# A change to a kernel

A Trainium2 kernel in raw Bass. Each change is traced through the code before it is run; then its result is given, and at the end why.

## The inputs

From the reference program:

~~~python
kernel_name = 'mk_adaln_d2_jaxref_r8_20d611'
~~~

The reference program's inputs, by name, type and shape:

~~~text
L0_attn_x: float32 [8, 256, 256]
L0_attn_Wq: float32 [256, 256]
L0_attn_Wk: float32 [256, 64]
L0_attn_Wv: float32 [256, 64]
L0_attn_Wo: float32 [256, 256]
L0_ffn_W1: float32 [1024, 256]
L0_ffn_W2: float32 [256, 1024]
L0_ffn_W3: float32 [1024, 256]
L0_c: float32 [8, 256]
L0_wmod: float32 [256, 1536]
L1_attn_Wq: float32 [256, 2048]
L1_attn_bq: float32 [2048]
L1_attn_Wk: float32 [256, 128]
L1_attn_bk: float32 [128]
L1_attn_Wv: float32 [256, 128]
L1_attn_bv: float32 [128]
L1_attn_Wo: float32 [2048, 256]
L1_attn_bo: float32 [256]
L1_ffn_gate_w: float32 [16, 256]
L1_ffn_w13: float32 [16, 352, 256]
L1_ffn_w2: float32 [16, 256, 176]
L1_ffn_sw13: float32 [704, 256]
L1_ffn_sw2: float32 [256, 352]
L1_c: float32 [8, 256]
L1_wmod: float32 [256, 1536]
~~~

## The kernel

This version passes the check below. Parts that the changes do not touch are left out, as marked.

~~~python
from contextlib import ExitStack
import concourse.bass as bass
from concourse import mybir
import numpy as np
F32 = mybir.dt.float32
F32R = mybir.dt.float32r
BF16 = mybir.dt.bfloat16
I32 = mybir.dt.int32
ALU = mybir.AluOpType
ACT = mybir.ActivationFunctionType
AX = mybir.AxisListType
P = 128
NB = 8
T = 256
D = 256
KC = D // P
TT = T // P
KV = 8
REP = 4
DH = 8
HID = 1024
HT = HID // P
EXP = 16
TOPK = 6
INNER = 176
SHARED = 2 * INNER
HALVES = 2 * EXP
SHH = 4
CHAIN_AT = 4
LATE_AT = 10
PROBS_AT = 8192
WIDE = 2 * INNER
WCOLS = WIDE + D
HK = INNER // 2
REGION = NB * T
NTOK = NB * T
PAIRS = NTOK * TOPK
NT = PAIRS // P + EXP
NSH = NB * TT * 2
NTT = NB * TT
SUMS = 3
C_IDX, C_W = D, D + 1
ROW = 288
XROWS = EXP * REGION + P
AROWS = NTOK + P
HEADS1 = 16
SC0 = DH ** -0.5
SC1 = 1.0 / 128
EPS = 1e-5
MASK = -1e38
# ... lines 51 to 57 stand in the diff
C_ID, C_HAD, C_MASK, C_COS, C_SIN = 0, P, 2 * P, 3 * P, 3 * P + T
C_ONES = C_SIN + T
C_ALL = C_ONES + 1
S_Q = C_ALL
S_K = S_Q + REP * 2 * P
S_ALL = S_K + 2 * 2 * P
def shape_constants():
    c = np.zeros((P, S_ALL), np.float32)
    c[:, C_ID:C_ID + P] = np.eye(P)
    had = np.ones((1, 1), np.float32)
    while had.shape[0] < P:
        had = np.block([[had, had], [had, -had]])
    c[:, C_HAD:C_HAD + P] = had
    t = np.arange(P)
    c[:, C_MASK:C_MASK + P] = np.where(t[None, :] > t[:, None], MASK, 0.0)
    theta = (1.0 / np.float32(10000.0) ** (np.arange(0, DH, 2, dtype=np.float32) / DH)).astype(np.float32)
    freqs = np.outer(np.arange(T, dtype=np.float32), theta).astype(np.float32)
    d = np.arange(P) % DH
    c[:, C_COS:C_COS + T] = np.cos(freqs).T[d % (DH // 2)]
    c[:, C_SIN:C_SIN + T] = np.sin(freqs).T[d % (DH // 2)] * np.where(d < DH // 2, -1.0, 1.0)[:, None]
    for g in range(4):
        for d in range(DH):
            for r in range(REP):
                row = 32 * g + DH * r + d
                q = S_Q + r * 2 * P + 32 * g + d
                c[row, q] = c[row, q + DH] = 1.0
                c[row, q + P + 2 * DH] = 1.0
            for h in range(2):
                row = 32 * h + DH * g + d
                k = S_K + h * 2 * P + 32 * g + d
                c[row, k] = c[row, k + 2 * DH] = 1.0
                c[row, k + P + DH] = 1.0
        c[32 * g + 3 * DH:32 * g + 3 * DH + 2, C_ONES] = 1.0
# ... lines 91 to 104 stand in the diff
    pad = np.zeros((P, ROW), np.float32)
    pad[:, C_IDX] = NTOK + t
    return b, f, pad
def spread(ap, axis, n):
    shape = list(ap.shape)
    shape[axis] = n
    return ap.to_broadcast(shape)
def wait(eng, sem, b, per, n):
    v = b * per + n
    if v > 0:
        eng.wait_ge(sem, v)
class Order:
    def __init__(self, sem):
        self.sem, self.n = sem, 0
    def __call__(self, eng, ins):
        self.n += 1
        ins.then_inc(self.sem, 1)
        eng.wait_ge(self.sem, self.n)
def a_bank(u):
    return 4 if u < NTT else u % 2
def g_bank(q):
    return 2 if q % 2 == 0 else 5
def h_bank(q):
    return 6 if q < NSH or q % 2 else 3
def y_bank(u):
    return 7 if u < NTT or u % 2 else 4
def tile_of(q):
    return q // 2 if q < NSH else q - NSH + NTT
def same_bank(q, bank):
    p = q - 1
    while p >= 0 and bank(p) != bank(q):
        p -= 1
    return p
def adaln_two_layers(nc, x, consts, routeb, routef, padrows, cT, wmod, wq, wk, wv, wo, w13, w2, wk1, wv1, bcol1, wo1,
                     bo1, gate, moe, gate_rows, hs, xs, acc, out):
    ctx = ExitStack()
    with ctx:
        def sb(name, shape, dt=F32):
            return ctx.enter_context(nc.sbuf_tensor(name, shape, dt))
# ... lines 144 to 153 left out
        WV1 = sb("wv1", [P, KC, P])
        BC1 = sb("bias_kv1", [P, 2])
        WO1 = sb("wo1_summed", [P, D])
        BO1 = sb("bo1", [P, D])
        GW = sb("gate_w", [P, KC, EXP])
        CT = sb("cond_T", [P, 2, KC, NB])
        CS = sb("cond_silu", [P, 2, KC, NB])
        MODC = sb("mod_cols", [P, 2, NB, 8])
        GB_ = [sb("gate_b_attn", [P, D]), sb("gate_b_ffn", [P, D])]
        LMX = sb("r_max", [P, TT])
        SE = sb("r_exp", [P, TT, EXP])
        ZZ = sb("r_sum", [P, TT])
        RZ = sb("r_rsum", [P, TT])
        S18 = sb("r_scores", [P, TT, EXP + 2])
        M8 = sb("r_top8", [P, TT, 8])
        RP = sb("r_replaced", [P, TT, EXP + 2])
        CW = sb("r_combine", [P, TT, EXP])
        WS = sb("r_wsum", [P, TT])
        SEL = sb("r_selected", [P, TT, EXP], BF16)
        PO = sb("r_place", [P, TT, EXP])
        MP = sb("r_places", [P, TT, 8])
        CNT = sb("r_counts", [P, NB + 1, EXP], BF16)
        SC = sb("r_selected_both", [P, EXP], BF16)
        IDB = sb("ident_bf16", [P, P], BF16)
        HALF = sb("minus_half", [P, TT])
        ST, MV, VE, RS = ([[sb(f"{n}{l}{w}", [P] + shape) for w in "af"] for l in range(2)] for n, shape in (
            ("bn", [TT, 6]), ("mv", [TT, 2]), ("ve", [TT]), ("rstd", [TT])))
        with nc.sbuf_tensor("tile_onehot", [P, NT, EXP], BF16) as OH, nc.sbuf_tensor("tile_y", [P, 4, D], F32) as YS, \
                nc.sbuf_tensor("tile_index", [P, NT], I32) as IX:
            OHT = YS[:, :, :].rearrange("p a d -> p (a d)").bitcast(BF16)[:, 0:NT * EXP].rearrange(
                "p (i e) -> p i e", e=EXP)
        XN = [sb("xn_attn", [P, TT, D]), sb("xn_ffn", [P, TT, D])]
        HTT = [sb("hT_attn", [P, KC, T]), sb("hT_ffn", [P, KC, T])]
        HFH = sb("hT_ffn_high", [P, KC, T], F32R)
        HFL = sb("hT_ffn_low", [P, KC, T], F32R)
# ... lines 189 to 195 stand in the diff
        TE = sb("tile_ends", [P, 4, EXP])
        TS = sb("tile_sums", [P, 4])
        def slot(j, per):
            def of(j):
                return 1 if j % 3 == 0 and j == per - 1 else j % 3
            before = j - 1
            while of(before % per) != of(j):
                before -= 1
            return of(j), before
        ACCR = aliased("acc_rows", [P, NB, SUMS, TT * D])
        WALL = aliased("moe_weights", [P, HALVES, 2, WCOLS], F32R)
        RAWS = [(0, SHH), (SHH, LATE_AT), (10, 14), (14, 18), (18, 22), (22, 26), (26, 30), (30, 32)]
        with ExitStack() as over:
            RAW = [over.enter_context(nc.sbuf_tensor(f"moe_raw{lo}", [P, hi - lo, 2, WCOLS], F32)) for lo, hi in RAWS]
        def raw_half(n):
            i = max(i for i, (lo, _) in enumerate(RAWS) if lo <= n)
            return RAW[i][:, n - RAWS[i][0], 1, :]
        WE = WALL[:, :, :, :].rearrange("p (e k) h c -> p e (k h c)", k=2)
        with ExitStack() as over:
            over.enter_context(nc.sbuf_tensor("chain_start", [P, CHAIN_AT * 2 * WCOLS], F32))
            def s1(name, shape, dt=F32):
                return over.enter_context(nc.sbuf_tensor(name, shape, dt))
            XN2 = s1("xn_1", [P, TT, D])
            HT2 = s1("hT_1", [P, KC, T])
            L1B = s1("attn1", [P, 3, T])
            HR = s1("token_rows", [P, 2, TT, ROW])
            GB2 = s1("gate_b_1", [P, D])
            SM = s1("softmax1", [P, 8])
        KT1, VT1, OT1 = L1B[:, 0, :], L1B[:, 1, :], L1B[:, 0, :]
        V1 = L1B[:, 2, :].rearrange("p (i d) -> p i d", i=TT)
        NM1, NMB1, DEN1, RDN1 = SM[:, 0:2], SM[:, 2:4], SM[:, 4:6], SM[:, 6:8]
        layer0 = ExitStack()
        SETUP = layer0.enter_context(nc.sbuf_tensor("setup_area", [P, 10 * 2 * WCOLS], F32))
        WMOD = SETUP[:, 0:6144].rearrange("p (l k n) -> p l k n", l=2, k=KC)
        WO1RAW = SETUP[:, 0:4096].rearrange("p (h d) -> p h d", h=HEADS1)
# ... lines 231 to 273 left out
        WKEEP = sb("moe_all", [P, HALVES, 2, WCOLS], F32R)
        XT = sb("tile_rows", [P, 4, ROW])
        YB = [sb(f"shared_y{i}", [P, D]) for i in range(2)]
        RFL = sb("route_tables", [P, F_ALL - F_ROW])
        CMP = YS[:, 0, :].rearrange("p (e f) -> p e f", e=EXP)
        CC = RFL[:, F_LT - F_ROW:F_LT - F_ROW + NT]
# ... lines 280 to 297 left out
        RANK = B_RT[:, 2 * EXP:4 * EXP]
# ... lines 299 to 319 left out
        (cs_ready, mod_ps, mod_sb, modT_ps, modc_ready, gr_ready, w2_ps, w2_ping, w2_done, w2_split, w13_split,
         wo1_done, wo1_ps, consts_ready, late_high, early_done) = (sem(n) for n in (
            "cond_ready", "mod_in_psum", "mod_in_sbuf", "modT_in_psum", "mod_cols_ready", "gate_rows_ready",
            "w2_in_psum", "w2_evacuated", "w2_ready", "w2_split", "w13_split", "wo1_ready", "wo1_in_psum", "consts_ready",
            "late_high", "early_done"))
        late_low = sem("late_low")
# ... lines 326 to 379 left out
        NLATE = HALVES - LATE_AT
        def late_at(q):
            n = q - 6
            return LATE_AT + n if 0 <= n < NLATE else None
        LAST_AT = [-4, -3, -2, -1, 0, 1, 7, 8, 9, 10]
# ... lines 385 to 387 left out
        def _(sp):
# ... lines 389 to 405 left out
            sp.dma_start(BO1[:, :], spread(bo1.rearrange("(a d) -> a d", a=1), 0, P)).then_inc(ld_rest, 16)
            sp.dma_start(GW[:, :, :], gate).then_inc(ld_rest, 16)
            sp.dma_start(TRI1[:, :], routeb.bitcast(BF16)).then_inc(ld_route, 16)
            sp.dma_start(RF[:, :], routef[:, 0:F_ROW]).then_inc(ld_route, 16)
# ... lines 410 to 414 left out
            def gate_row(layer, side, b):
# ... lines 416 to 418 left out
                sp.dma_start(to[:, :], spread(gate_rows[layer, b:b + 1, side, :], 0, P)).then_inc(n["gate_in"], 16)
# ... lines 420 to 423 left out
            def turn0(ia, jf, nxt):
# ... lines 425 to 428 left out
                if ia == 1:
# ... lines 430 to 432 left out
                    sp.dma_start(RAW[0][:, :, 1, :], moe[:, HALVES:HALVES + SHH, :]).then_inc(ld_early, 16)
# ... lines 434 to 453 left out
            sp.dma_start(RFL[:, :], routef[:, F_ROW:F_ALL]).then_inc(ld_route, 16)
# ... lines 455 to 498 left out
            for i in range(4, NT):
                load_tile(i)
                if i % 8 == 0 and i // 8 - 3 in range(NB):
# ... lines 502 to 504 left out
                    sp.dma_start(GBALL[:, b, :], spread(gate_rows[1, b:b + 1, 1, :], 0, P)).then_inc(gates_stored, 16)
            for h in range(SUMS):
                sp.wait_ge(added[h], 16 * len(range(h, NT, SUMS)))
# ... lines 508 to 516 left out
        def _(po):
            order = Order(pool_steps)
            order(po, po.memset(HALF[:, :], -0.5))
            def norm(layer, which, b):
# ... lines 521 to 523 left out
                wait(po, m["mv"], b, 1, 1)
                wait(po, m["xn"], b, 1, 0)
                order(po, po.tensor_scalar(ve[:, :], mv[:, :, 1], EPS, None, ALU.add))
                po.tensor_tensor(rs[:, :], ve[:, :], HALF[:, :], ALU.pow).then_inc(m["rstd"], 1)
            def low_tile(j, b, per, high, low):
                i, _ = slot(j, per)
                wait(po, s[high], b, per, j + 1)
                po.tensor_tensor(HL[i][:, :], HB[i][:, :], HH[i][:, :].bitcast(F32), ALU.subtract)\
                    .then_inc(s[low], 1)
            def setup_splits():
                po.wait_ge(w2_split, 1)
                po.tensor_tensor(W2LO[:, :, :], W2F[:, :, :], W2HI[:, :, :].bitcast(F32), ALU.subtract)\
                    .then_inc(w2_split, 1)
                po.wait_ge(w13_split, 1)
                po.tensor_tensor(W13L[:, :, :, :], W13RAW[:, :, :, :], W13H[:, :, :, :].bitcast(F32), ALU.subtract)\
                    .then_inc(w13_split, 1)
            def early(n):
                po.wait_ge(ld_early, 16)
                hi = WALL[:, n, 0, :]
                po.tensor_copy(hi, raw_half(n)).then_inc(early_done, 1)
                po.wait_ge(early_done, 2 * n + 1)
                po.tensor_tensor(WALL[:, n, 1, :], raw_half(n), hi.bitcast(F32), ALU.subtract).then_inc(early_done, 1)
            def send(b, k):
                par = b % 2
                po.wait_ge(s["placed"], b + 1)
                po.wait_ge(s["row_done"], b + 1)
                po.wait_ge(s["row_set"], b + 1)
                if b == 0:
                    po.wait_ge(rows_ready, 16 * (NB + 2 * SUMS))
                for tt in range(TT):
                    po.indirect_dma_start(xs[:, :], bass.IndirectOffsetOnAxis(ap=IDX[par][:, tt, k:k + 1], axis=0),
                                          HR[:, par, tt, :], None).then_inc(sent[par], 16)
            def turn0(ia, jf, nxt):
# ... lines 557 to 571 left out
                if 2 <= ia < 2 + SHH:
                    early(ia - 2)
                tile(3)
                def causal(g, part, count):
                    pr = PR[g % 4][:, 0:4 * T].rearrange("p (r t) -> p r t", r=REP)[:, :, 0:P] if part == 0 else \
                        PR[g % 4][:, 4 * T:6 * T].rearrange("p (r t) -> p r t", r=REP)
                    wait(po, s["exp_done"], ia, 2 * KV, count)
                    po.affine_select(out=pr, in_=pr, compare_op=ALU.is_ge, fill=0.0, base=0,
                                     pattern=[[0, REP], [1, P]], channel_multiplier=-1).then_inc(s["masked"], 1)
                for g in range(KV):
                    if g % 2 == 0:
                        causal(g, 0, 2 * g + 2)
                    else:
                        causal(g - 1, 1, 2 * g + 1)
                        causal(g, 1, 2 * g + 1)
                        causal(g, 0, 2 * g + 2)
                    if g == 0 and c1 is not None:
                        norm(1, "attn", c1)
                    if g in POOL0_CTX:
                        tile(POOL0_CTX[g])
                    if g == 2 and nxt is not None:
                        norm(0, "attn", nxt)
                if c2 is not None:
                    for k in range(3):
                        send(c2, k)
                tile(7)
            norm(0, "attn", 0)
            layer0_turns(turn0)
            norm(0, "ffn", NB - 1)
            norm(1, "ffn", B5)
            norm(1, "attn", A7)
            for i in range(3 * HT):
                if i % 3 == 2:
                    low_tile(i // 3, NB - 1, HT, "high", "low")
                if i in (5, 8, 11):
                    send(B5 - 1, 3 + (i - 5) // 3)
            norm(1, "ffn", A7)
            send(B5, 0)
            norm(1, "attn", B7)
            for k in range(1, TOPK):
                send(B5, k)
            for k in range(4):
                send(B6, k)
# ... lines 615 to 622 stand in the diff
                po.wait_ge(s["y1_done"], u + 1)
                if i == 0:
                    for par in range(2):
                        po.wait_ge(sh_stored[par], 16 * NTT // 2)
                if i >= SUMS:
                    po.wait_ge(added[i % SUMS], 16 * (i // SUMS))
                po.indirect_dma_start(acc[i % SUMS][:, :], bass.IndirectOffsetOnAxis(ap=IX[:, i:i + 1], axis=0),
                                      YS[:, i % 4, :], None, compute_op=ALU.add).then_inc(added[i % SUMS], 16)
        @block.scalar
        def _(act):
            act.dma_start(xs[EXP * REGION:XROWS, :], padrows).then_inc(rows_ready, 16)
            for h in range(SUMS):
                act.dma_start(acc[h][NTOK:AROWS, :], padrows[:, 0:D]).then_inc(rows_ready, 16)
            for h in range(1, SUMS):
                act.dma_start(acc[h][0:NTOK, :].rearrange("(n p) d -> p n d", p=P),
                              spread(padrows[:, 0:D].rearrange("p (a d) -> p a d", a=1), 1, NTT)).then_inc(rows_ready, 16)
            def init_rows(b):
                n = EXP // NB * REGION
                act.dma_start(xs[b * n:(b + 1) * n, :].rearrange("(n q r) c -> n q (r c)", q=16, r=8),
                              spread(padrows.rearrange("(a q r) c -> a q (r c)", a=1, q=16), 0, n // P)).then_inc(rows_ready, 16)
            act.wait_ge(ld_x, 32)
            nc.scalar.activation(CS[:, :, :, :], CT[:, :, :, :], ACT.Tanh, scale=0.5).then_inc(act_setup, 1)
            act.wait_ge(w2_ps, 1)
            nc.scalar.activation(W2PING.rearrange("p a d -> p (a d)"), PS[:, 4:8, :].rearrange("p b n -> p (b n)"),
                                 ACT.Copy, scale=1.0 / 64).then_inc(w2_ping, 1)
            def high_weights():
                act.wait_ge(ld_selqk, 16)
                nc.scalar.activation(SELQ[:, :, :, :], SELQK[:, 0:S_K - S_Q].rearrange("p (r h n) -> p r h n", r=REP, h=2),
                                     ACT.Copy)
                nc.scalar.activation(SELK[:, :, :, :], SELQK[:, S_K - S_Q:S_ALL - S_Q].rearrange("p (c h n) -> p c h n", c=2, h=2),
                                     ACT.Copy).then_inc(act_setup, 1)
                act.wait_ge(w2_done, 1)
                nc.scalar.activation(W2HI[:, :, :], W2F[:, :, :], ACT.Copy).then_inc(w2_split, 1)
            def split_hT(layer, b):
                m = L[layer]["ffn"]
                wait(act, m["hT"], b, 1, 1)
# ... lines 659 to 824 left out
            def tile_high(q):
# ... lines 826 to 828 left out
                nc.scalar.activation(HH[q % 3][0:HK, :], BK[h_bank(q)][0:HK, 0:T], ACT.Copy,
                                     scale=0.5 if q < NSH else 1.0).then_inc(s["high"], 1)
            def tile_y(u):
                q = 2 * u + 1 if u < NTT else u - NTT + NSH
# ... lines 833 to 843 left out
            def x_high(u):
                act.wait_ge(s["xT_ps"], u + 1)
                if u >= 2:
                    used = 2 * (u - 2) + 1 if u - 2 < NTT else u - 2 - NTT + NSH
                    act.wait_ge(s["gu_ps"], G0 + used + 1)
                nc.scalar.activation(HFH[:, u % 2, :], BK[a_bank(u)][:, 0:D], ACT.Copy).then_inc(s["x_high"], 1)
            def high_half(n):
                nc.scalar.activation(WALL[:, n, 0, :], raw_half(n), ACT.Copy).then_inc(late_high, 1)
# ... lines 852 to 862 left out
            for q in range(-2, NSH + NT + 1):
                if q == -1:
                    act.wait_ge(L[0]["ffn"]["x_done"], NB)
                if q + 2 < NSH and q % 2 == 0:
                    x_high((q + 2) // 2)
                if NSH <= q + 2 < NSH + NT:
                    x_high(tile_of(q + 2))
                if 0 <= q + 1 < NSH + NT:
                    tile_tanh(q + 1)
                if 0 <= q < NSH + NT:
                    tile_high(q)
                if 0 <= q - 1 and (q - 1 >= NSH or q % 2 == 0):
# ... lines 875 to 882 left out
                if q == NSH - 10:
# ... lines 884 to 886 left out
                    act.dma_start(RAW[1][:, :, 1, :], moe[:, SHH:LATE_AT, :]).then_inc(ld_last, 16)
                if q == NSH + 1:
                    act.wait_ge(s["low"], G0 + NSH)
                    act.wait_ge(s["down_used"], G0 + NSH)
                    act.dma_start(RAW[0][:, :, 1, :], moe[:, 0:SHH, :]).then_inc(ld_last, 16)
                if q - NSH in LAST_AT:
                    n = LATE_AT - 1 - LAST_AT.index(q - NSH)
                    act.wait_ge(ld_last, 16 if n >= SHH else 32)
                    high_half(n)
        @block.vector
        def _(dve):
# ... lines 898 to 918 left out
            def norm(layer, which, b, to):
# ... lines 920 to 926 left out
                for tt in range(TT):
                    ins = dve.tensor_scalar(to[:, tt, :], xtile(b, tt), MV[layer][side][:, tt, 0:1],
                                            RS[layer][side][:, tt:tt + 1], ALU.subtract, ALU.mult)
                ins.then_inc(m["xn"], 1)
            def low_hT(layer, b):
                m = L[layer]["ffn"]
                wait(dve, m["hT_split"], b, 2, 1)
                dve.tensor_tensor(HFL[:, :, :], HTT[1][:, :, :], HFH[:, :, :].bitcast(F32), ALU.subtract)\
                    .then_inc(m["hT_split"], 1)
            def residual(b):
                m = L[0]["attn"]
                Y = XN[0][:, :, :]
                g = spread(GB_[0][:, :].rearrange("p (a d) -> p a d", a=1), 1, TT)
# ... lines 940 to 944 left out
            def ffn_residual(layer, b, Y, used, per, read, half):
                m = L[layer]["ffn"]
                if half != 1:
                    wait(dve, s[used], b, per, per)
                    wait(dve, m["gate_in"], b, 16, 16)
                    dve.tensor_tensor(Y, FO.rearrange("p (t d) -> p t d", t=TT),
                                      spread(GB_[1][:, :].rearrange("p (a d) -> p a d", a=1), 1, TT), ALU.mult)\
# ... lines 952 to 990 left out
            for h, src, dst in ((1, W2PING, W2RAW), (2, W2RAW, W2PING), (4, W2PING, W2F[:, :, :])):
# ... lines 992 to 994 left out
                ins = dve.tensor_tensor(o[:, :, 1, :], v[:, :, 0, :], v[:, :, 1, :], ALU.subtract)
# ... lines 996 to 1011 left out
            def low_qk(b, c):
                rows = P if c < 2 else 64
                wait(dve, s["qk_high"], b, 3, {2: 1, 0: 2, 1: 3}[c])
                dve.tensor_tensor(QL[0:rows, c, :], QR[0:rows, c, :], QH[0:rows, c, :].bitcast(F32),
                                  ALU.subtract).then_inc(s["qk_split"], 1)
# ... lines 1017 to 1026 left out
            def turn0(ia, jf, nxt):
# ... lines 1028 to 1042 left out
                def split_maxima(c):
# ... lines 1044 to 1047 left out
                    dve.tensor_tensor(NMS[:, :, c, 1, :, :], nm, NMS[:, :, c, 0, :, :].bitcast(F32), ALU.subtract)\
# ... lines 1049 to 1091 left out
                def contexts(n):
# ... lines 1093 to 1097 left out
                    for g in range(4):
                        ins = dve.tensor_tensor(
                            CX[:, tt, (4 * q + g) * 32:(4 * q + g + 1) * 32].rearrange("p (r d) -> p r d", r=REP),
                            v[:, g, :, 0:DH],
                            spread(rd[:, g, :].rearrange("p (r o) -> p r o", o=1), 2, DH), ALU.mult)
# ... lines 1103 to 1118 left out
                        mean(0, "attn", nxt)
                    if g == 4:
                        part("max", c1)
                    if g == 5 and nxt is not None:
                        norm(0, "attn", nxt, XN[0])
                keep(KV - 2)
                contexts(0)
                contexts(1)
                keep(KV - 1)
                contexts(2)
                contexts(3)
                part("softmax", c1)
                part("wo", c1)
                tile(7)
                if nxt is not None:
                    if prev is not None:
                        wait(dve, L[0]["ffn"]["x_done"], prev, 1, 1)
                    start0(nxt)
                part("wo_add", c1)
                residual(b)
            def gated(q):
                hid, bank = HB[q % 3][:, 0:INNER], BK[g_bank(q)]
                dve.wait_ge(s["tanh"], G0 + q + 1)
                dve.scalar_tensor_tensor(hid, hid, 1.0, bank[:, 0:INNER], ALU.add, ALU.mult).then_inc(s["act1"], 1)
                dve.wait_ge(s["act1"], q + 1)
                if q < NSH:
                    dve.tensor_tensor(hid, hid, bank[:, INNER:WIDE], ALU.mult).then_inc(s["hid"], 1)
                else:
                    i = q - NSH
                    dve.wait_ge(s["weighted"], i + 1)
                    dve.scalar_tensor_tensor(hid, hid, CC[:, i:i + 1], bank[:, INNER:WIDE], ALU.mult, ALU.mult)\
                        .then_inc(s["hid"], 1)
            def tile_low(q):
                dve.wait_ge(s["high"], G0 + q + 1)
                hi, ps = HH[q % 3][0:HK, :].bitcast(F32), BK[h_bank(q)][0:HK, 0:T]
                if q < NSH:
# ... lines 1155 to 1164 stand in the diff
                wait(dve, s["lg_ps"], b, 1, 1)
                dve.tensor_reduce(LMX[:, :], B_RT[:, 0:TT * EXP].rearrange("p (t e) -> p t e", t=TT), AX.X, ALU.max,
                                  negate=True).then_inc(s["lmax"], 1)
            def route(b, st):
                wait(dve, s["lexp"], b, TT, TT)
                st(dve, dve.reciprocal(RZ[:, :], ZZ[:, :]))
                for tt in range(TT):
                    ins = dve.tensor_scalar(S18[:, tt, 0:EXP], SE[:, tt, :], RZ[:, tt:tt + 1], None, ALU.mult)
                st(dve, ins)
                for tt in range(TT):
                    ins = dve.max(M8[:, tt, :], S18[:, tt, 0:EXP])
                st(dve, ins)
                st(dve, dve.memset(M8[:, :, TOPK:8], -1.0))
                for tt in range(TT):
                    ins = dve.match_replace(RP[:, tt, :], M8[:, tt, :], S18[:, tt, :], -2.0)
                st(dve, ins)
            def route2(b, st):
                st(dve, dve.tensor_scalar(SEL[:, :, :], RP[:, :, 0:EXP], -1.5, None, ALU.is_lt))
                st(dve, dve.tensor_tensor(SC[:, :], SEL[:, 0, :], SEL[:, 1, :], ALU.add))
                dve.tensor_tensor(CNT[:, b + 1, :], CNT[:, b, :], SC[:, :], ALU.add).then_inc(s["selected"], 1)
            def row_weights(b, st):
                st(dve, dve.tensor_tensor(CW[:, :, :], S18[:, :, 0:EXP], SEL[:, :, :], ALU.mult))
                st(dve, dve.tensor_reduce(WS[:, :], CW[:, :, :], AX.X, ALU.add))
                st(dve, dve.tensor_scalar(WS[:, :], WS[:, :], 1e-20, None, ALU.add))
                st(dve, dve.reciprocal(WS[:, :], WS[:, :]))
                if b >= 2:
                    dve.wait_ge(sent[b % 2], 16 * TT * TOPK * (b // 2))
                    dve.wait_ge(kept[b % 2], 16 * (b // 2))
                for tt in range(TT):
                    row = HR[:, b % 2, tt, :]
                    dve.tensor_copy(row[:, C_IDX:C_IDX + 1], RF[:, F_TOK + TT * b + tt:F_TOK + TT * b + tt + 1])
                    ins = dve.tensor_scalar(row[:, C_W:C_W + EXP], CW[:, tt, :], WS[:, tt:tt + 1], 0.5, ALU.mult, ALU.mult)
                ins.then_inc(s["row_set"], 1)
            def place(b, st):
                dve.wait_ge(s["rank_ps"], b + 1)
                base = spread(RF[:, F_BASE:F_BASE + EXP].rearrange("p (a e) -> p a e", a=1), 1, TT)
                st(dve, dve.tensor_tensor(PO[:, :, :], RANK.rearrange("p (t e) -> p t e", t=TT), base, ALU.add))
                st(dve, dve.tensor_tensor(PO[:, :, :], PO[:, :, :], SEL[:, :, :], ALU.mult))
                for tt in range(TT):
                    ins = dve.max(MP[:, tt, :], PO[:, tt, :])
                st(dve, ins)
                dve.tensor_scalar(IDX[b % 2][:, :, :], MP[:, :, :], -1.0, None, ALU.add).then_inc(s["placed"], 1)
            def tables(st):
                dve.wait_ge(s["rank_ps"], NB)
                dve.wait_ge(ld_route, 48)
                off = F_ROW
                step_ = RFL[:, F_STEP - off:F_STEP - off + EXP].rearrange("p (a j) -> p a j", a=1)
                lt = RFL[:, F_LT - off:F_LT - off + EXP * EXP].rearrange("p (e f) -> p e f", e=EXP)
                tiles, ends, starts, done = (TE[:, i, :] for i in range(4))
                st(dve, dve.tensor_tensor(CMP[:, :, :], spread(COUNT.rearrange("p (e a) -> p e a", a=1), 2, EXP),
                                          spread(step_, 1, EXP), ALU.is_gt))
                st(dve, dve.tensor_reduce(tiles, CMP[:, :, :], AX.X, ALU.add))
                st(dve, dve.tensor_tensor(CMP[:, :, :], spread(tiles.rearrange("p (a e) -> p a e", a=1), 1, EXP), lt, ALU.mult))
                st(dve, dve.tensor_reduce(ends, CMP[:, :, :], AX.X, ALU.add))
                st(dve, dve.tensor_tensor(starts, ends, tiles, ALU.subtract))
            def tables2(st):
                off = F_ROW
                col = RFL[:, F_COL - off:F_COL - off + 1]
                tiles, ends, starts, done = (TE[:, i, :] for i in range(4))
                st(dve, dve.tensor_scalar(done, ends, col, None, ALU.is_le))
                st(dve, dve.tensor_reduce(TS[:, 0:1], done, AX.X, ALU.add))
                st(dve, dve.tensor_tensor(done, done, tiles, ALU.mult))
                st(dve, dve.tensor_reduce(TS[:, 1:2], done, AX.X, ALU.add))
                st(dve, dve.tensor_scalar(TS[:, 2:3], TS[:, 0:1], float(REGION // P), col, ALU.mult, ALU.add))
                st(dve, dve.tensor_tensor(TS[:, 2:3], TS[:, 2:3], TS[:, 1:2], ALU.subtract))
                st(dve, dve.tensor_scalar(TAB[:, 0:1], TS[:, 2:3], float(P), float(EXP * REGION), ALU.mult, ALU.min))
# ... lines 1231 to 1238 stand in the diff
                    st(dve, dve.tensor_tensor(OHT, at, ends, ALU.is_ge))
                if n == 2:
                    dve.tensor_tensor(OH[:, :, :], OH[:, :, :], OHT, ALU.subtract).then_inc(s["onehot"], 1)
                    dve.wait_ge(s["onehot"], 1)
            def chain(what, b):
                if what == "mean":
                    mean(1, "attn", b)
                if what == "norm":
                    if b == 0:
                        dve.wait_ge(wo1_done, 1)
                        order(dve, dve.memset(S18[:, :, :], -1.0))
                        order(dve, dve.memset(CNT[:, 0, :], 0.0))
                        order(dve, dve.memset(HR[:, :, :, :], 0.0))
                        dve.wait_ge(ld_route, 32)
                    norm(1, "attn", b, x1(b))
                if what == "max":
                    wait(dve, s["s1_ps"], b, 1, 1)
                    order(dve, dve.tensor_reduce(NM1, bank1("scores", b).rearrange("p (t i) -> p t i", t=TT), AX.X, ALU.max,
                                                 negate=True))
                    dve.tensor_scalar(NMB1, NM1, SC1, None, ALU.mult).then_inc(s["nmb1"], 1)
                if what == "softmax":
                    wait(dve, s["exp1"], b, TT, TT)
                    order(dve, dve.reciprocal(RDN1, DEN1))
                if what == "wo":
                    wait(dve, s["wo1_ps"], b, 1, 1)
                    for tt in range(TT):
                        ins = dve.scalar_tensor_tensor(x1(b)[:, tt, :], bank1("wo", b)[:, tt * D:(tt + 1) * D],
                                                       RDN1[:, tt:tt + 1], BO1[:, :], ALU.mult, ALU.add)
                    ins.then_inc(s["wo1_read"], 1)
                if what == "wo_add":
                    Y, m = x1(b)[:, :, :], L[1]["attn"]
                    wait(dve, s["wo1_read"], b, 1, 1)
                    wait(dve, m["gate_in"], b, 16, 16)
                    order(dve, dve.tensor_tensor(Y, Y, spread(GB2[:, :].rearrange("p (a d) -> p a d", a=1), 1, TT), ALU.mult))
                    dve.tensor_tensor(xboth(b), xboth(b), Y, ALU.add).then_inc(m["x_done"], 1)
# ... lines 1274 to 1291 left out
                if what in ("from_start", "past_end", "onehot"):
                    onehot(order, ("from_start", "past_end", "onehot").index(what))
            start0(0)
            layer0_turns(turn0)
            mean(0, "ffn", NB - 1)
            norm(0, "ffn", NB - 1, XN[1])
            residual0(NB - 2)
            low_hT(0, NB - 1)
            for i in range(3 * HT):
                if i % 3 == 1:
                    hidden0(NB - 1, i // 3)
                for what, b in FIN_DVE.get(i, ()):
                    chain(what, b)
            def weight(i):
                u = NTT + i
                dve.wait_ge(ld_tile[u % 4], 16 * (u // 4 + 1))
                w = XT[:, u % 4, C_W:C_W + EXP]
                dve.tensor_tensor_reduce(w, w, OH[:, i, :], 1.0, 0.0, ALU.mult, ALU.add, CC[:, i:i + 1])
                dve.tensor_copy(IX[:, i:i + 1], XT[:, u % 4, C_IDX:C_IDX + 1]).then_inc(s["weighted"], 1)
            def x_low(u):
                dve.wait_ge(s["x_high"], u + 1)
                dve.tensor_tensor(HFL[:, u % 2, :], BK[a_bank(u)][:, 0:D], HFH[:, u % 2, :].bitcast(F32), ALU.subtract)\
                    .then_inc(s["x_low"], 1)
            x_low(0)
            residual0(NB - 1)
            for q in range(-2, NSH + NT):
                if -2 < q < NSH - 2 and q % 2 == 0:
                    x_low((q + 2) // 2)
                if NSH <= q + 2 < NSH + NT:
                    x_low(tile_of(q + 2))
                    weight(q + 2 - NSH)
                if 0 <= q + 1 < NSH + NT:
                    gated(q + 1)
                if 0 <= q:
                    tile_low(q)
                for what, b in SH_DVE.get(q, ()):
# ... lines 1328 to 1336 stand in the diff
                dve.wait_ge(ld_acc[b // 2], 32 * SUMS)
                for h in range(1, SUMS):
                    order(dve, dve.tensor_tensor(a0, a0, ACCR[:, b, h, :], ALU.add))
                v = a0.rearrange("p (t d) -> p t d", t=TT)
                order(dve, dve.tensor_tensor(v, v, spread(GBALL[:, b:b + 1, :], 1, TT), ALU.mult))
                dve.tensor_tensor(xboth(b), xboth(b), v, ALU.add).then_inc(s["tail_dve"], 1)
        @block.tensor
        def _(pe):
            mm = nc.tensor.matmul
            def xnT(layer, which, b, bank, src=None):
                side = 0 if which == "attn" else 1
                m = L[layer][which]
                wait(pe, m["xn"], b, 1, 1)
                for k in range(KC):
                    for tt in range(TT):
                        ins = nc.tensor.transpose(bank[:, k * T + tt * P:k * T + (tt + 1) * P],
                                                  (XN[side] if src is None else src)[:, tt, k * P:(k + 1) * P], ident)
                ins.then_inc(m["xnT"], 1)
            def product3(out, terms, low_ready=None):
                first = True
                for mi, wi in ((0, 0), (0, 1), (1, 0)):
                    if mi == 1 and low_ready is not None:
                        low_ready()
                    for n, (w, m) in enumerate(terms):
                        last = mi == 1 and n == len(terms) - 1
                        ins = mm(out, w[wi], m[mi], start=first, stop=last)
                        first = False
                return ins
            def mod_rows(l, c):
                for k in range(KC):
                    ins = mm(B_MOD[l][c][0:NB, :], CS[:, l, k, :], WMOD[:, l, k, c * 512:(c + 1) * 512],
                             start=(k == 0), stop=(k == KC - 1))
                ins.then_inc(mod_ps, 1)
            def mod_cols(l):
                pe.wait_ge(mod_sb, 3 * l + 3)
                for a in range(2):
                    for sc in range(2):
                        for k in range(KC):
                            col = (3 * a + sc) * D + k * P
                            at = ((a * 2 + sc) * KC + k) * NB
                            ins = nc.tensor.transpose(B_MODT[l][:, at:at + NB], MODR[:, col:col + P], ident[0:NB, 0:NB])
# ... lines 1378 to 1438 left out
            def chain(what, b, after=None, count=None):
# ... lines 1440 to 1499 left out
                if what == "rank":
# ... lines 1501 to 1504 left out
                    for tt in range(TT):
                        at = RANK[:, tt * EXP:(tt + 1) * EXP]
                        mm(at, TRI1[:, 0:P], SEL[:, tt, :], start=True, stop=False)
                        if tt == 1:
                            mm(at, TRI1[:, P:2 * P], SEL[:, 0, :], start=False, stop=False)
                        ins = mm(at, TRI1[:, P:2 * P], CNT[:, b, :], start=False, stop=True)
                    if b == NB - 1:
                        ins = mm(COUNT, TRI1[:, P:2 * P], CNT[:, NB, :], start=True, stop=True)
                    ins.then_inc(s["rank_ps"], 1)
            def turn0(ia, jf, nxt):
# ... lines 1515 to 1559 left out
                def scores(n):
# ... lines 1561 to 1564 left out
                    for gg in range(4):
# ... lines 1566 to 1577 left out
                        mm(bank, IDB[:, :], spread(mk, 1, heads), start=True, stop=False, skip_group_check=True)
# ... lines 1579 to 1636 left out
                def st(out, g, chunk):
                    c, R = g // 4, slice(32 * (g % 4), 32 * (g % 4) + 3 * DH + 2)
                    if chunk < 2:
                        ins = mm(out, KST[R, c, 0:P], QST[R, c, 2 * chunk:2 * chunk + 2, :], start=True, stop=True)
                    else:
                        ins = mm(out, KST[R, c, P:T], QST[R, c, :, P:T], start=True, stop=True)
                    return ins
# ... lines 1644 to 1730 left out
            def gate_up(q, expert):
# ... lines 1732 to 1738 left out
                if q < NSH:
                    half = q % 2
                    if q < 2:
                        pe.wait_ge(early_done, 2 * SHH)
                    w = lambda k, lo: WALL[:, 2 * half + k, lo, 0:WIDE]
# ... lines 1744 to 1755 left out
            def tile_down(q, expert):
# ... lines 1757 to 1763 left out
                if q < NSH:
                    half = q % 2
                    first, last = half == 0, half == 1
                    w = lambda k, lo: WALL[0:HK, 2 * half + k, lo, WIDE:WCOLS]
# ... lines 1768 to 1770 left out
                terms(BK[y_bank(u)][:, 0:D], x, w, first, last).then_inc(s["down_used"], 1)
            def xT(u):
                pe.wait_ge(ld_tile[u % 4], 16 * (u // 4 + 1))
                b = same_bank(u, a_bank)
                if b >= 0:
                    pe.wait_ge(s["x_low"], b + 1)
                for k in range(KC):
                    ins = nc.tensor.transpose(BK[a_bank(u)][:, k * P:(k + 1) * P], XT[:, u % 4, k * P:(k + 1) * P], ident)
                ins.then_inc(s["xT_ps"], 1)
            proj_k(0)
            proj_v(0)
            layer0_turns(turn0)
            pe.wait_ge(wo1_done, 1)
            down0(NB - 2, HT - 3)
            down0(NB - 2, HT - 2)
            down0(NB - 2, HT - 1)
            xnT(0, "ffn", NB - 1, GUP[1])
            gu0(NB - 1, 0)
            pe.wait_ge(s["wo_read"], NB)
            for i in range(3 * HT):
                j = i // 3
                if i % 3 == 0 and j + 1 < HT:
                    gu0(NB - 1, j + 1)
                if i % 3 == 1 and j > 0:
                    down0(NB - 1, j - 1)
                for what, b in FIN_PE.get(i, ()):
                    chain(what, b)
            xT(0)
            down0(NB - 1, HT - 1)
            experts = {}
            for q in range(-2, NSH + NT + 1):
                i = q - NSH
                if q == 0:
                    pe.wait_ge(L[0]["ffn"]["x_done"], NB)
                if -2 < q < NSH - 2 and q % 2 == 0:
                    xT((q + 2) // 2)
                if NSH <= q + 2 < NSH + NT:
                    xT(tile_of(q + 2))
                if i == -1:
                    pe.wait_ge(late_low, NLATE)
                if i == LAST_USED:
                    pe.wait_ge(late_low, HALVES)
                if 0 <= q + 1 < NSH + NT:
                    gate_up(q + 1, experts.get(i + 1))
                for what, b in SH_PE.get(q, ()):
                    chain(what, b)
                if NSH <= q + 2 < NSH + NT:
                    if i == -2:
                        pe.wait_ge(s["tab_ready"], 1)
                    experts[i + 2] = pe.value_load(TAB[i + 2:i + 3, 1:2], min_val=0, max_val=EXP - 1)
                if 0 <= q < NSH + NT:
                    hid_back(q)
                if 0 <= q - 1:
                    tile_down(q - 1, experts.pop(i - 1, None))
def kernel(**inputs):
    import concourse.bacc as bacc
    from concourse.bass_utils import run_bass_kernel_spmd
    nc = bacc.Bacc("TRN2", target_bir_lowering=False, num_devices=1)
    a = {k: np.asarray(v) for k, v in inputs.items()}
    def swapped(w):
        w = w.reshape(D, -1, 2, DH // 2)
        return w[:, :, ::-1, :].reshape(D, -1)
    def rows(*parts):
        w = np.stack(parts)
        return w.reshape(len(parts), -1, P, w.shape[-1]).transpose(2, 1, 0, 3)
    def one(w):
        return rows(w)[:, :, 0, :]
    w13 = np.concatenate([a["L1_ffn_w13"], a["L1_ffn_sw13"].reshape(2, 2, INNER, D).transpose(1, 0, 2, 3)
                          .reshape(2, WIDE, D)])
    down = np.concatenate([a["L1_ffn_w2"], a["L1_ffn_sw2"].reshape(D, 2, INNER).transpose(1, 0, 2)])
    halves = np.zeros((EXP + 2, KC, P, WCOLS), w13.dtype)
    halves[:, :, :, 0:WIDE] = w13.transpose(0, 2, 1).reshape(EXP + 2, KC, P, WIDE)
    halves[:, :, 0:HK, WIDE:] = down.transpose(0, 2, 1).reshape(EXP + 2, KC, HK, D)
    halves = np.concatenate([halves[EXP - 1::-1], halves[EXP:]])
    routeb, routef, padrows = route_constants()
    arrays = {
        "x": a["L0_attn_x"].reshape(NB * T, D),
        "consts": shape_constants(),
        "routeb": routeb,
        "routef": routef,
        "padrows": padrows,
# ... lines 1852 to 1861 left out
        "bcol1": np.stack([a["L1_attn_bk"], a["L1_attn_bv"]], axis=1),
# ... lines 1863 to 1865 left out
        "moe": halves.reshape(HALVES + SHH, P, WCOLS).transpose(1, 0, 2),
    }
    arrays = {f"in_{k}": np.ascontiguousarray(v) for k, v in arrays.items()}
    args = [nc.dram_tensor(k, v.shape, mybir.dt.from_np(v.dtype), kind="ExternalInput").ap() for k, v in arrays.items()]
# ... lines 1870 to 1877 left out
~~~

## The check

Each version is built for the chip and then run in the instruction-level simulator with its race detector on. The run must end, and the outputs must be finite and agree with the reference within bounds. A version can fail by a data race, a semaphore race, a deadlock, NaN or inf, wrong values, a read of memory that it has not written, or a refusal by the build. The simulator fills memory that was never written with NaN and refuses most reads of bytes that still belong to an earlier tile.

## Change 1, to the kernel above

~~~diff
--- before.py
+++ after.py
@@ -51,7 +51,7 @@
 BF16_ONE = 0x3f80
 F_BASE, F_TOK = 0, EXP
 F_ROW = F_TOK + NB * TT
-F_LT = F_ROW + NT
+F_LT = F_ROW
 F_STEP = F_LT + EXP * EXP
 F_COL = F_STEP + EXP
 F_ALL = F_COL + 1
@@ -91,14 +91,14 @@
     return c
 def route_constants():
     t = np.arange(P)
-    b = np.zeros((P, 2 * P), np.uint16)
+    b = np.zeros((P, 2 * P + NT), np.uint16)
     b[:, 0:P] = np.where(t[:, None] < t[None, :], BF16_ONE, 0)
     b[:, P:2 * P] = BF16_ONE
+    b[:, 2 * P:] = (np.arange(NT, dtype=np.float32).view(np.uint32) >> 16).astype(np.uint16)
     f = np.zeros((P, F_ALL), np.float32)
     e = np.arange(EXP)
     f[:, F_BASE:F_BASE + EXP] = e * REGION + 1
     f[:, F_TOK:F_TOK + NB * TT] = t[:, None] + P * np.arange(NB * TT)[None, :]
-    f[:, F_ROW:F_ROW + NT] = np.arange(NT)
     f[:, F_LT:F_LT + EXP * EXP] = (e[None, :] <= e[:, None]).astype(np.float32).reshape(-1)
     f[:, F_STEP:F_STEP + EXP] = P * e
     f[:, F_COL] = t
@@ -189,7 +189,7 @@
         HB = [sb(f"hid{i}", [P, T]) for i in range(3)]
         HH = [sb(f"hid_high{i}", [P, T], F32R) for i in range(3)]
         HL = [sb(f"hid_low{i}", [P, T], F32R) for i in range(3)]
-        TRI1 = sb("rank_rows", [P, 2 * P], BF16)
+        TRI1 = sb("rank_rows", [P, 2 * P + NT], BF16)
         RF = sb("route_base", [P, F_ROW])
         IDX = [sb(f"places{i}", [P, TT, 8], I32) for i in range(2)]
         TAB = sb("tile_table", [P, 2], I32)
@@ -615,8 +615,16 @@
             norm(1, "ffn", B7)
             for k in range(4, TOPK):
                 send(B6, k)
+            def low_half(n):
+                po.wait_ge(late_high, n - LATE_AT + 1)
+                po.tensor_tensor(WALL[:, n, 1, :], raw_half(n), WALL[:, n, 0, :].bitcast(F32), ALU.subtract)\
+                    .then_inc(late_low, 1)
+            for n in range(LATE_AT, LATE_AT + 10, 2):
+                low_half(n)
             for k in range(TOPK):
                 send(B7, k)
+            for n in range(LATE_AT + 10, HALVES, 2):
+                low_half(n)
             for i in range(NT):
                 u = NTT + i
                 po.wait_ge(s["weighted"], i + 1)
@@ -1155,10 +1163,8 @@
                     dve.scalar_tensor_tensor(HL[q % 3][0:HK, :], ps, 0.5, hi, ALU.mult, ALU.subtract).then_inc(s["low"], 1)
                 else:
                     dve.tensor_tensor(HL[q % 3][0:HK, :], ps, hi, ALU.subtract).then_inc(s["low"], 1)
-            lows = [0]
-            def low_half(n):
-                lows[0] += 1
-                dve.wait_ge(late_high, lows[0])
+            def low_half(n, made):
+                dve.wait_ge(late_high, made)
                 dve.tensor_tensor(WALL[:, n, 1, :], raw_half(n), WALL[:, n, 0, :].bitcast(F32), ALU.subtract)\
                     .then_inc(late_low, 1)
             def max2(b):
@@ -1231,8 +1237,10 @@
                 st(dve, dve.tensor_scalar(TS[:, 3:4], TS[:, 0:1], float(EXP - 1), -1.0, ALU.min, ALU.mult))
                 dve.tensor_scalar(TAB[:, 1:2], TS[:, 3:4], float(EXP - 1), None, ALU.add).then_inc(s["tab_ready"], 1)
             def onehot(st, n):
-                at = spread(RFL[:, 0:NT].rearrange("p (i a) -> p i a", a=1), 2, EXP)
-                ends, starts = (spread(TE[:, i:i + 1, :], 1, NT) for i in (1, 2))
+                at = spread(TRI1[:, 2 * P:2 * P + NT].rearrange("p (i a) -> p i a", a=1), 2, EXP)
+                if n == 0:
+                    st(dve, dve.tensor_copy(SEL[:, :, :], TE[:, 1:3, :]))
+                ends, starts = (spread(SEL[:, i:i + 1, :], 1, NT) for i in (0, 1))
                 if n == 0:
                     st(dve, dve.tensor_tensor(OH[:, :, :], at, starts, ALU.is_ge))
                 if n == 1:
@@ -1328,9 +1336,11 @@
                     chain(what, b)
                 n = late_at(q)
                 if n is not None:
-                    low_half(n)
+                    if n % 2:
+                        low_half(n, n - LATE_AT + 1)
                 if q - NSH in LAST_AT:
-                    low_half(LATE_AT - 1 - LAST_AT.index(q - NSH))
+                    made = LAST_AT.index(q - NSH)
+                    low_half(LATE_AT - 1 - made, NLATE + made + 1)
             dve.wait_ge(gates_stored, 16 * (2 + NB))
             for b in range(NB):
                 a0 = ACCR[:, b, 0, :]
~~~

### Trace

**Step 1. Hunks in order.**
1. `F_LT = F_ROW`: the tile-number row leaves the fp32 table; F_LT, F_STEP, F_COL and F_ALL drop by NT.
2. `route_constants`: `routeb` gains NT bf16 columns; the fp32 copy goes.
3. `TRI1` becomes [P, 2P+NT] bf16.
4. Pool gains `low_half` for even n of 10..30, split around `send(B7, k)`; it reads `RAW`, reads and writes `WALL`, waits on `late_high`, increments `late_low`.
5. DVE `low_half(n, made)` takes its count as an argument.
6. `onehot` reads `TRI1` and a bf16 copy of ends and starts placed in `SEL`.
7. The DVE loop keeps only odd n of the late halves, and all ten LAST halves.

**Step 2. Table sizes and constants.** NT = 2048·6/128 + 16 = 112. The values 0..111 have at most 7 significant bits, so truncating their fp32 words to the upper 16 bits is exact in bf16. `sp.dma_start(TRI1[:, :], routeb.bitcast(BF16))` moves 2·128+112 = 368 columns on both sides. The matmuls use `TRI1[:, 0:P]` and `TRI1[:, P:2 * P]`, unchanged. TRI1 grows by 224 bytes per partition and RFL shrinks by 448. The shapes agree and no space is added.

**Step 3. Does the shorter RFL break `CC`?** `CC = RFL[:, F_LT - F_ROW:F_LT - F_ROW + NT]` is now columns 0..111. LT is 0..255, STEP 256..271, COL 272. CC therefore overwrites LT only. LT is read in `tables`, while `weight(0)` is reached at q = 30 and needs OH, which the one-hot steps make from the `ends` of `tables`. Both are on DVE, and the reads of LT go through `st`. The overlay is harmless.

**Step 4. `onehot` through SEL.** SEL is [P, 2, 16] bf16 and `TE[:, 1:3, :]` is [P, 2, 16] fp32: ends at index 0 and starts at index 1 after the copy, which matches `for i in (0, 1)`. The largest end is at most 112, exact in bf16. The copy passes through `st`, so DVE waits for it before the comparisons. The readers of SEL on PE are the rank matmuls; `dve.wait_ge(s["rank_ps"], NB)` in `tables` covers the last of them. The DVE readers are `route2`, `row_weights` and `place`; their position against `onehot` lies in the SH_DVE table, which is left out, so nothing is concluded from it. OHT needs 112·16 = 1792 bf16 elements against 2048 in YS, as before. No printed line makes this hunk wrong.

**Step 5. Pool operands and the `late_high` counts.** Pool reads and writes SBUF only, with the same subtraction that `early` already makes there. For n = 10 it waits for late_high 1; for n = 18, 9; for n = 20, 11; for n = 30, 21. The former DVE counter ran 1, 2, 3, … over n = 10, 11, 12, …, so value n − 9 is the one for half n. On DVE odd n uses `n - LATE_AT + 1`: n = 11 gives 2, n = 31 gives 22. The LAST halves use NLATE + made + 1, with NLATE = 22: 23 for n = 9 and 32 for n = 0. ACT's increments stay in one order on one FIFO engine. The producer side holds.

**Step 6. Can Pool's new order deadlock?** `low_half(18)` needs late_high 9, which ACT makes in its tile loop. The left-out ACT lines hold the late calls, but the former DVE needed the same counts at q = 6..27. `send(B7, ...)` then needs `placed`, and afterwards n = 20..30 need late_high up to 21. No printed wait of ACT or DVE in that stretch asks for a Pool half. No cycle shows.

**Step 7. Who raises `late_low`, and who waits on it?** PE has two waits: `if i == -1: pe.wait_ge(late_low, NLATE)`, that is 22, and later `pe.wait_ge(late_low, HALVES)`, that is 32. Before the change DVE made all 32 increments in queue order: n = 10..31 at q = 6..27, then LAST from q = NSH − 4 = 28. Count 22 thus meant exactly that halves 10..31 were done.

Now DVE gives 11 increments for odd n and Pool 11 for even n. DVE also gives LAST increments to the same semaphore. The question is whether a LAST increment can come before PE passes the wait of 22.

**Step 8. Hand run near the boundary.** NSH = 8·2·2 = 32, and LAST_AT begins −4, −3, −2, −1, so DVE runs `low_half(9)` at q = 28, `low_half(8)` at 29, `low_half(7)` at 30. PE stops at i = −1, which is q = 31, before `gate_up(32)`. At PE's q = 30 `gate_up(31)` has already been issued, so DVE's `gated(31)` at q = 30 can finish. At q = 31 DVE blocks in `gated(32)`, whose tanh depends on `gate_up(32)`. So DVE can have made 11 + 3 = 14 increments while PE stands at the wait.

The wait of 22 then needs only 8 from Pool: n = 10, 12, 14, 16, 18, 20, 22, 24. Halves 26, 28 and 30 may still be unwritten in their low part.

**Step 9. Does anything else force Pool's last halves first?** LAST halves wait for `late_high` 23 and up, raised by ACT after `act.wait_ge(ld_last, 16 ...)`. ACT's conversions and the RAW[1] load follow no printed wait on `late_low`. The waits just before that load are left out; even if they require Pool's sends of B7, Pool issues n = 20..30 after those sends, so the completed sends say nothing of these halves. PE's other waits at that point are on tiles (`xT(tile_of(q + 2))`, `tab_ready`), and the loaded tiles depend on sends, again ahead of n = 20..30. The first step of Pool's tile loop comes after these halves, but it waits on `y1_done`, which PE raises later. Nothing printed orders Pool's n = 26..30 before PE's wait.

**Step 10. What the loose wait leads to.** Value 22 can be met by different sets of increments, from Pool or from DVE's LAST halves. The following `gate_up` reads a WALL half chosen at run time, `experts`, among 10..31 for early experts, so a low part could be read while Pool writes it. That would be a data race or stale bytes, as a consequence of the same count. The architecture page of the Trainium skill says engines run in parallel and are ordered only by semaphores, so Pool and DVE program orders do not combine. The final wait of 32 is sound, since 32 is the total of all increments.

**Step 11. Weighing.** The tables, the bf16 row, the SEL copy and the `late_high` counts hold on the printed lines. The fault is the shared `late_low`: the threshold 22 no longer names the 22 late halves, because at least three DVE LAST increments can stand in for Pool increments. This is a structural ambiguity that the race detector can see whatever the timing. An unordered access to WALL ranks second, since it depends on which expert is selected. The forecast is a semaphore race at PE's wait for NLATE.

Verdict before the run: it fails with a semaphore race (chance of passing: 10 in 100).

### Result

The version failed with a semaphore race.

~~~text
SemaphoreRace: PE (I-15873) waits for semaphore $151 late_low >= 22, which can be met by Pool (I-3077) (incremented it to 3), Pool (I-3079) (incremented it to 4), Pool (I-3081) (incremented it to 5), Pool (I-3083) (incremented it to 7), Pool (I-3085) (incremented it to 9), Pool (I-3141) (incremented it to 11), Pool (I-3143) (incremented it to 13), Pool (I-3145) (incremented it to 15), Pool (I-3147) (incremented it to 17), Pool (I-3149) (incremented it to 19) and also by Pool (I-3077) (incremented it to 3), Pool (I-3079) (incremented it to 4), Pool (I-3081) (incremented it to 5), Pool (I-3083) (incremented it to 7), Pool (I-3085) (incremented it to 9), Pool (I-3141) (incremented it to 11), Pool (I-3143) (incremented it to 13), Pool (I-3145) (incremented it to 15), Pool (I-3147) (incremented it to 17), DVE (I-9219) (incremented it to 24): on hardware the wait may pass after either.
~~~

## Trying a fix

Step 8 found it. PE (I-15873) waits for late_low >= 22; the message's two sets differ in Pool I-3149 (made 19) and DVE I-9219 (made 24). The repair gives Pool's 11 even halves their own semaphore, and both PE waits count DVE's alone: 11, then 21.

~~~diff
--- before.py
+++ after.py
@@ -324,4 +324,5 @@
             "late_high", "early_done"))
         late_low = sem("late_low")
+        late_even = sem("late_even")
         def names(layer, which):
             some = ("mv", "rstd", "xn", "xnT", "hT") + (("hT_split",) if (layer, which) == (0, "f") else ())
@@ -619,5 +620,5 @@
                 po.wait_ge(late_high, n - LATE_AT + 1)
                 po.tensor_tensor(WALL[:, n, 1, :], raw_half(n), WALL[:, n, 0, :].bitcast(F32), ALU.subtract)\
-                    .then_inc(late_low, 1)
+                    .then_inc(late_even, 1)
             for n in range(LATE_AT, LATE_AT + 10, 2):
                 low_half(n)
@@ -1818,7 +1819,8 @@
                     xT(tile_of(q + 2))
                 if i == -1:
-                    pe.wait_ge(late_low, NLATE)
+                    pe.wait_ge(late_low, NLATE // 2)
+                    pe.wait_ge(late_even, NLATE // 2)
                 if i == LAST_USED:
-                    pe.wait_ge(late_low, HALVES)
+                    pe.wait_ge(late_low, HALVES - NLATE // 2)
                 if 0 <= q + 1 < NSH + NT:
                     gate_up(q + 1, experts.get(i + 1))
~~~

Each semaphore now has one raising engine. DVE's first 11 increments are the odd halves and its 21 include all ten LAST halves; Pool's 11 are 10 to 30. Later DVE increments follow the counted ones in order. The risks are a wait on late_low in a left-out line, one more semaphore, and a fault around SEL or Pool's order that the first message hid. These are modest. Chance of passing: 85 in 100.

The patched version passed the check.

The run confirms that one semaphore per engine clears the message, and that no fault hidden behind it shows in the simulator; the patched version was not run on a chip. The patch cures the fault: PE still waits for all 22 late halves before `gate_up(32)`, and the split between Pool and DVE stays. It gives up one more semaphore and no part of the change. The lowered second wait was not tested alone.

## Why change 1 failed

The deciding rule comes from the message: a wait must not be satisfiable by different sets of increments. Where every increment is 1, as here, an extra increment is harmless only if it is ordered after the wait or after the increments that the wait counted. DVE's first three LAST increments are ordered after DVE's odd halves, but after neither Pool's even halves nor PE's wait. In the kernel before, DVE alone made all 32, in queue order.

A run on a chip could give wrong values: nothing printed makes Pool's last low halves finish before PE's `gate_up`, and `halves[EXP - 1::-1]` puts expert 0 in halves 30 and 31. The architecture page of the Trainium skill calls unsynchronised access to the same memory a real hazard. The failing version was not run on one.

The trace in hindsight. The forecast was right, and by the right cause. Steps 7 and 8 decided it, and both hold. Step 11's "at least three" is loose, since three is also the most: by step 8 DVE blocks in `gated(32)` after `low_half(7)`, so no fourth LAST increment can come before PE's wait. Step 9's clause that PE raises `y1_done` has no printed line behind it and is likely false: Pool reads `YS` in SBUF after that wait, PE writes PSUM only, and `tile_y` stands on ACT. The forecast rests on neither. Step 4 left the place of `route2`, `row_weights` and `place` against `onehot` open because the table is left out, step 6 left the late calls of ACT unseen, and step 9 the waits before the RAW[1] load. The patched version keeps the SEL copy, the CC overlay and the `late_high` counts and passes, which settles those for the simulator. The second fault of step 10, PE reading a WALL low half while Pool writes it, has the same loose wait as its cause, and the patched version does not have it.

To carry over. When work that one engine counted on a semaphore is split between two engines, recount each wait on it: check whether later increments of one engine can reach the threshold in place of the other's missing ones.
